# A change to a kernel

A Trainium2 kernel in raw Bass. Each change is traced through the code before it is run; then its result is given, and at the end why.

## The inputs

The reference program's inputs, by name, type and shape:

~~~text
x: float32 [32, 128, 256]
ctx_1024: float32 [32, 128, 256]
mask_BxS2_ik0: int32 [32, 128]
g_xattn: float32 [2]
g_ffn: float32 [2]
L0_xattn_W_Q: float32 [256, 256]
L0_xattn_b_Q: float32 [256]
L0_xattn_W_K: float32 [256, 256]
L0_xattn_b_K: float32 [256]
L0_xattn_W_V: float32 [256, 256]
L0_xattn_b_V: float32 [256]
L0_xattn_W_O: float32 [256, 256]
L0_xattn_b_O: float32 [256]
L0_ffn_router_w: float32 [256, 8]
L0_ffn_router_b: float32 [8]
L0_ffn_W1: float32 [8, 256, 1024]
L0_ffn_b1: float32 [8, 1024]
L0_ffn_W2: float32 [8, 1024, 256]
L0_ffn_b2: float32 [8, 256]
L1_xattn_Wq: float32 [256, 256]
L1_xattn_Wk: float32 [256, 256]
L1_xattn_Wv: float32 [256, 256]
L1_ffn_router_w: float32 [8, 256]
L1_ffn_w_gate: float32 [8, 512, 256]
L1_ffn_w_up: float32 [8, 512, 256]
L1_ffn_w_down: float32 [8, 256, 512]
~~~

## The kernel

This version passes the check below. Parts that the changes do not touch are left out, as marked.

~~~python
from contextlib import ExitStack
import numpy as np
import concourse.bass as bass
from concourse import mybir
F32 = mybir.dt.float32
I32 = mybir.dt.int32
U32 = mybir.dt.uint32
ACT = mybir.ActivationFunctionType
ALU = mybir.AluOpType
AX = mybir.AxisListType
B, S, D, NH, DK = 32, 128, 256, 16, 16
T = B * S
E = 8
F0, F1 = 1024, 512
G = 4
NG = B // G
TS = 256
REG = T + TS
NT = (2 * T - E) // TS + E
ROW = D + 1
W0N = 2 * F0 + 8 * D + 8
W1N = 2 * 2 * F1 + 4 * D
EPS = 1e-5
NEG = 1e9
JIT = 0.02
MAGIC = 0x5F3759DF
C_ID, C_UT, C_ONE, C_CAUS = 0, 128, 256, 384
C_IOTA = 512
C_REG = C_IOTA + 32
C_LT = C_REG + 32
C_TILE = C_LT + 64
C_TOK = C_TILE + NT
C_PAD = C_TOK + 2 * B
NC_ = C_PAD + ROW
def constants():
# ... lines 36 to 41 left out
    c[:, C_IOTA:C_IOTA + 32] = np.tile(np.arange(E), G)
    c[:, C_REG:C_REG + 32] = np.tile(np.arange(E) * REG, G)
# ... lines 44 to 52 left out
    def __init__(self, sem=None, val=None):
        self.sem, self.val, self.used = sem, val, False
class Queue:
    def __init__(self, sem):
        self.sem, self.ops = sem, []
    def __call__(self, fn, *waits):
        tok = Tok(self.sem)
        self.add(fn, waits, tok)
        return tok
    def dma(self, fn, done, *waits):
        tok = done.next()
        self.add(fn, waits, tok)
        return tok
    def add(self, fn, waits, tok):
        flat = []
        for w in waits:
            flat += [x for x in w if x is not None] if isinstance(w, (list, tuple)) else ([] if w is None else [w])
        for w in flat:
            w.used = True
        self.ops.append((fn, flat, tok))
    def number(self):
        n = 0
        for _, _, tok in self.ops:
            if tok.sem is self.sem and tok.used:
                n += 1
                tok.val = n
    def play(self, eng):
        seen = {}
        for fn, waits, tok in self.ops:
            need = {}
            for w in waits:
                if w.val > need.get(w.sem.name, (0, None))[0]:
                    need[w.sem.name] = (w.val, w.sem)
# ... lines 86 to 95 left out
    def __init__(self, sem):
        self.sem, self.n = sem, 0
    def next(self):
        self.n += 16
        return Tok(self.sem, self.n)
class Ring:
    def __init__(self, bufs):
        self.bufs, self.last, self.i = bufs, [[] for _ in bufs], -1
    def take(self):
        self.i = (self.i + 1) % len(self.bufs)
        was = self.last[self.i]
        self.last[self.i] = []
        return self.bufs[self.i], was, self.last[self.i]
def program(nc, A):
    ctx = ExitStack()
    with ctx:
        def sb(name, shape, dt=F32):
            return ctx.enter_context(nc.sbuf_tensor(name, shape, dt))
        def sem(name):
            return ctx.enter_context(nc.semaphore(name))
        def done(name):
            return Done(sem(name))
        xs_d = nc.dram_tensor("xs_scr", (E * REG, ROW), F32, kind="Internal").ap()
        ys_d = nc.dram_tensor("ys_scr", (2 * T, D), F32, kind="Internal").ap()
        xs1_d = nc.dram_tensor("xs1_scr", (E * REG, ROW), F32, kind="Internal").ap()
        ys1_d = nc.dram_tensor("ys1_scr", (2 * T, D), F32, kind="Internal").ap()
        cst = sb("cst", [128, NC_])
        X = sb("X", [128, B, D])
        KX = sb("KX", [128, 3, 2, 2, 8, 128])
        U1 = sb("U1", [128, W0N])
        U2 = sb("U2", [128, W0N])
        U3 = sb("U3", [128, 5120])
        XN = sb("XN", [128, G, D])
        XR = sb("XR", [128, 2, 2, G, ROW])
        VA = sb("VA", [128, 2, G, NH, 17])
        ON = sb("ON", [128, 2, D])
        OT = sb("OT", [128, 2, 2, 128])
        WQ = sb("WQ", [128, 2, D])
        WK = sb("WK", [128, 2, D])
        WV = sb("WV", [128, 2, D])
        WO = sb("WO", [128, 2, D])
        U4 = sb("U4", [128, 4 * ROW + 4 * D])
        MK = sb("MK", [128, 2, G, 128])
        MI = sb("MI", [128, 2, G, 128], I32)
# ... lines 140 to 145 left out
        th = sb("th", [128, 4])
        b2s = sb("b2s", [128, 2, D])
        xi = sb("xi", [128, 2, 2], I32)
        st6 = sb("st6", [128, 2, G, 6])
        mv = sb("mv", [128, 2, G, 2])
# ... lines 151 to 154 left out
        LG = sb("LG", [128, G, E])
# ... lines 156 to 158 left out
        MM = sb("MM", [128, 2, G, E])
        SEL = sb("SEL", [128, G, E])
        rt = sb("rt", [128, 8, G, E])
        PX = sb("PX", [128, G, E])
        PM = sb("PM", [128, 2, G, E])
        PF = sb("PF", [128, 2, G])
        PI = sb("PI", [128, 2, 2, G], I32)
        GA = sb("GA", [128, 2, 2, B])
        CR = sb("CR", [128, B + 1, E])
        tl = sb("tl", [128, 4, E])
        tli = sb("tli", [128, 2, E], I32)
        tlm = sb("tlm", [128, E, E])
        tge = sb("tge", [128, NT, E])
        tv = sb("tv", [128, 4, NT])
        tvi = sb("tvi", [128, 2, NT], I32)
        pdi = sb("pdi", [128, E], I32)
        QT = U1[:, 0:2048].rearrange("p (r t n) -> p r t n", r=2, t=2)
        KT = U1[:, 2048:4096].rearrange("p (r t n) -> p r t n", r=2, t=2)
        XT = U2[:, 0:1024].rearrange("p (t n) -> p t n", t=2)
        CT = U2[:, 1024:2048].rearrange("p (t n) -> p t n", t=2)
        CX = U2[:, 2048:4096].rearrange("p (r g d) -> p r g d", r=2, g=G)
        PB = U3[:, 0:3072].rearrange("p (r h k) -> p r h k", r=3, h=8)
        PT = U3[:, 3072:5120].rearrange("p (r h k) -> p r h k", r=2, h=8)
        HB = U3[:, 0:4096].rearrange("p (r f n) -> p r f n", r=2, f=8)
        FX = U3[:, 4096:5120].rearrange("p (r t n) -> p r t n", r=2, t=2)
        YL = U4[:, 0:8 * D].rearrange("p (r k d) -> p r k d", r=4, k=2)
        xt = U4[:, 0:4 * ROW].rearrange("p (r a d) -> p r a d", r=2, a=2)
        yo = U4[:, 4 * ROW:4 * ROW + 4 * D].rearrange("p (r a d) -> p r a d", r=2, a=2)
        PS = [ctx.enter_context(nc.psum_tensor(f"ps{i}", [128, 512], F32)) for i in range(8)]
        pe, dve, act, pool = (Queue(sem(n)) for n in ("s_pe", "s_dve", "s_act", "s_pool"))
        sp = Queue(sem("s_sp"))
        ident = cst[:, C_ID:C_ID + 128]
        d_w = done("d_w")
        d_ctx = [done(f"d_ctx{i}") for i in range(2)]
        d_mi = [done(f"d_mi{i}") for i in range(2)]
        d_k = [done(f"d_k{i}") for i in range(3)]
        d_yl = [done(f"d_yl{i}") for i in range(4)]
        d_sc = [done(f"d_sc{i}") for i in range(2)]
        d_fw = [done(f"d_fw{i}") for i in range(2)]
        d_fx = [done(f"d_fx{i}") for i in range(2)]
        d_fy = [done(f"d_fy{i}") for i in range(2)]
        d_pad = done("d_pad")
        d_w2 = done("d_w2")
        d_out = done("d_out")
        d_reg = done("d_reg")
        tw = []
        def load(dst, src, d=d_w):
            tw.append(sp.dma(lambda e: e.dma_start(dst, src), d))
        load(cst[:, :], A["consts"])
        xin = A["x"].rearrange("b s d -> s b d")
        load(X[:, 0:G, :], xin[:, 0:G, :])
        for w, n in ((WQ, "W_Q"), (WK, "W_K"), (WV, "W_V"), (WO, "W_O")):
            load(w[:, :, :], A["L0_xattn_" + n].rearrange("(t p) n -> p t n", p=128))
        for i, n in enumerate(("b_Q", "b_K")):
            load(bqk[:, i, :], A["L0_xattn_" + n])
        load(bv[:, :], A["L0_xattn_b_V"].partition_broadcast(128))
        load(bo[:, :], A["L0_xattn_b_O"].partition_broadcast(128))
        load(rw[:, 0, :, :], A["rw0"].rearrange("(t p) n -> p t n", p=128))
        load(rw[:, 1, :, :], A["rw1"].rearrange("(t p) n -> p t n", p=128))
        load(rb[:, :], A["L0_ffn_router_b"].partition_broadcast(128))
        load(gt[:, 0:2], A["g_xattn"].partition_broadcast(128))
        load(gt[:, 2:4], A["g_ffn"].partition_broadcast(128))
# ... lines 221 to 232 left out
        o_ring = Ring([PS[5]])
        def mm(out, lhsT, rhs, first, last):
            return lambda e: e.matmul(out, lhsT, rhs, start=first, stop=last)
        last = {}
        def users(key):
            return last.setdefault(key, [])
        def fresh(key):
            was = last.get(key, [])
            last[key] = []
            return was
        def layernorm_scale(r, t_stats):
            v, y, a, b = (rs[:, r, i, :] for i in range(4))
            t0 = dve(lambda e: e.tensor_scalar(v, mv[:, r, :, 1], EPS, None, ALU.add), t_stats, fresh(("rs", r)))
            t1 = dve(lambda e: e.tensor_scalar(rsi[:, r, 0, :], v.bitcast(I32), 1, None, ALU.arith_shift_right), t0)
            t2 = dve(lambda e: e.tensor_scalar(rsi[:, r, 1, :], rsi[:, r, 0, :], -1.0, float(MAGIC), ALU.mult, ALU.add), t1)
            cur, tc = rsi[:, r, 1, :].bitcast(F32), t2
            for n in range(4):
                ta = pool(lambda e, c=cur: e.tensor_tensor(a, c, c, ALU.mult), tc)
                tb = pool(lambda e: e.tensor_tensor(b, a, v, ALU.mult), ta)
                tb = pool(lambda e: e.tensor_scalar(b, b, -0.5, 1.5, ALU.mult, ALU.add), tb)
                tc = pool(lambda e, c=cur: e.tensor_tensor(y, c, b, ALU.mult), tb)
                cur = y
            return y, tc
        def attention_phase(L, t_ysc):
# ... lines 257 to 280 left out
            def load_ctx(g):
                r = g % 2
                stage[("ctx", g)] = sp.dma(lambda e: e.dma_start(
                    CX[:, r], A["ctx_1024"].rearrange("b s d -> s b d")[:, g * G:(g + 1) * G, :]), d_ctx[r], fresh(("cx", r)))
                if L == 1:
                    stage[("mi", g)] = sp.dma(lambda e: e.dma_start(
                        MI[:, r], A["mask_BxS2_ik0"][g * G:(g + 1) * G, :].rearrange("b s -> (b s)").partition_broadcast(128)
                        .rearrange("p (b s) -> p b s", b=G)), d_mi[r], fresh(("mi", r)))
            def prep_ln(g):
# ... lines 290 to 305 left out
                if L == 1:
# ... lines 307 to 311 left out
                    stage[("mk", g)] = pool(lambda e: e.tensor_tensor(MK[:, r], MK[:, r], ca, ALU.add), ta)
            def transposed(dst, src, waits_src, waits_dst):
                out = []
                for t in range(2):
                    bank, was, now = misc.take()
                    for j in range(G):
                        tp = pe(lambda e, j=j, t=t, bank=bank: e.transpose(bank[:, j * 128:(j + 1) * 128], src[:, j, t * 128:(t + 1) * 128], ident),
                                waits_src, was, t_load)
                    ta = act(lambda e, t=t, bank=bank: e.activation(dst[:, t], bank[:, :], ACT.Copy), tp, waits_dst)
                    now.append(ta)
                    out.append(ta)
                return tp, out
            def prep_t(g):
                tp, ta = transposed(XT, XN[:, :, :], t_ln1[g], fresh("xt"))
                users("xn").append(tp)
                stage[("xt", g)] = ta
            def prep_ct(g):
                r = g % 2
                tp, ta = transposed(CT, CX[:, r], [stage[("ctx", g)]], fresh("ct"))
                users(("cx", r)).append(tp)
                stage[("ct", g)] = ta
            def proj(dst, W, src, t_src, waits_dst, bias, scale):
                out = []
                for m in range(2):
# ... lines 336 to 338 left out
                    if L == 0:
                        ta = act(lambda e, m=m, bank=bank: e.activation(dst[:, m], bank[:, :], ACT.Identity, bias=bias[:, m:m + 1], scale=scale), tp, waits_dst, t_bq)
                    else:
                        ta = act(lambda e, m=m, bank=bank: e.activation(dst[:, m], bank[:, :], ACT.Copy, scale=scale), tp, waits_dst)
                    now.append(ta)
                    out.append(ta)
                return tp, out
            def prep_q(g):
                tp, ta = proj(QT[:, g % 2], WQ, XT, stage[("xt", g)], fresh(("qt", g % 2)), bqk[:, 0, :], 0.25)
                users("xt").append(tp)
                t_q[g] = ta
            def prep_k(g):
                r = g % 2
                tp, ta = proj(KT[:, r], WK, CT, stage[("ct", g)], fresh(("kt", r)), bqk[:, 1, :], 1.0)
                stage[("kt", g)] = ta
            def spread_k(g, h):
                r = g % 2
                v = (g * 2 + h) % 3
                w = fresh(("kx", v))
                for m in range(2):
                    for j in range(8):
                        tk = sp.dma(lambda e, m=m, j=j: e.dma_start(
                            KX[16 * j:16 * j + 16, v, :, m, j, :],
                            KT[16 * j:16 * j + 16, r, m, h * 256:h * 256 + 256].rearrange("p (b k) -> p b k", b=2)),
                            d_k[v], stage[("kt", g)], w, t_kz)
                users(("kt", r)).append(tk)
                t_k[(g, h)] = tk
            def prep_v(g, h):
# ... lines 367 to 383 left out
                if h == 1:
                    users("ct").append(tp)
            def scores(u):
                b, m = u // 2, u % 2
                g, j = b // G, b % G
                v = (b // 2) % 3
                (b0, b1), was, now = s_ring.take()
                for i, bank in enumerate((b0, b1)):
                    ts = pe(mm(bank[:, :], QT[:, g % 2, m, j * 128:(j + 1) * 128],
                               KX[:, v, b % 2, m, 4 * i:4 * i + 4, :].rearrange("p h k -> p (h k)"), True, True),
                            was, t_q[g], t_k[(g, j // 2)], t_kz)
                users(("kx", v)).append(ts)
                users(("qt", g % 2)).append(ts)
                pb = u % 3
                wp = fresh(("pb", pb))
                tm = []
                mr = u % 2
                halves = [bk[:, :].rearrange("p (h k) -> p h k", h=4) for bk in (b0, b1)]
                td = []
                if L == 1:
                    mk = MK[:, g % 2, j:j + 1, :].to_broadcast([128, 4, 128])
                    for i in range(2):
                        td.append(dve(lambda e, i=i: e.tensor_tensor(PB[:, pb, 4 * i:4 * i + 4], halves[i], mk, ALU.add),
                                      ts, wp, stage[("mk", g)]))
                    users(("mk", g % 2)).append(td[-1])
                    now.extend(td)
                    tmx = dve(lambda e: e.tensor_reduce(mx[:, mr], PB[:, pb], AX.X, ALU.max), td, fresh(("mx", mr)))
                    tsb = [dve(lambda e: e.tensor_tensor(PB[:, pb], PB[:, pb], mx[:, mr, :, None].to_broadcast([128, 8, 128]), ALU.subtract), tmx)]
                else:
                    tmx = [dve(lambda e, i=i: e.tensor_reduce(mx[:, mr, 4 * i:4 * i + 4], halves[i], AX.X, ALU.max), ts, fresh(("mx", mr)) if i == 0 else None)
                           for i in range(2)]
                    tsb = [dve(lambda e, i=i: e.tensor_tensor(PB[:, pb, 4 * i:4 * i + 4], halves[i],
                                                              mx[:, mr, 4 * i:4 * i + 4, None].to_broadcast([128, 4, 128]), ALU.subtract),
                               tmx[i], wp) for i in range(2)]
                    now.extend(tsb)
                users(("mx", mr)).extend(tsb)
                t_m[u] = tsb
            def probs(u):
                pb = u % 3
                t_p[u] = act(lambda e: e.activation(PB[:, pb], PB[:, pb], ACT.Exp), t_m[u])
            def turn(u, i):
                pb, pr = u % 3, u % 2
                bank, was, now = pt_ring.take()
                for h in range(4):
                    tp = pe(lambda e, h=h: e.transpose(bank[:, h * 128:(h + 1) * 128], PB[:, pb, 4 * i + h], ident), was, t_p[u])
                users(("pb", pb)).append(tp)
                ta = act(lambda e: e.activation(PT[:, pr, 4 * i:4 * i + 4].rearrange("p h k -> p (h k)"), bank[:, :], ACT.Copy),
                         tp, fresh(("pt", pr)) if i == 0 else None)
                now.append(ta)
                t_pt[(u, i)] = ta
# ... lines 434 to 463 left out
            def turn_o(b):
                if L == 1:
                    return
                r = b % 2
                bank, was, now = misc.take()
                for t in range(2):
                    tp = pe(lambda e, t=t: e.transpose(bank[:, t * 128:(t + 1) * 128], ON[:, r, t * 128:(t + 1) * 128], ident),
                            was, stage[("on", b)])
                users(("on", r)).append(tp)
                ta = act(lambda e: e.activation(OT[:, r].rearrange("p t n -> p (t n)"), bank[:, 0:256], ACT.Copy), tp, fresh(("ot", r)))
                now.append(ta)
                stage[("ot", b)] = ta
            def out_proj(b):
                if L == 1:
                    return
                r = b % 2
                bank, was, now = misc.take()
                for t in range(2):
                    tp = pe(mm(bank[:, 0:256], OT[:, r, t, :], WO[:, t], t == 0, t == 1), was, stage[("ot", b)])
                users(("ot", r)).append(tp)
                t3 = dve(lambda e: e.scalar_tensor_tensor(X[:, b], bank[:, 0:256], gate_x, X[:, b], ALU.mult, ALU.add), tp, stage[("xb", b)])
                now.append(t3)
                t_xup[b] = t3
            def stats2(b):
                j = b % G
                t1 = dve(lambda e: e.bn_stats(st6[:, 1, j], X[:, b]), t_xup[b], fresh(("st", 1, j)))
                t2 = dve(lambda e: e.bn_aggr(mv[:, 1, j], st6[:, 1, j]), t1, fresh(("mv", 1, j)))
                stage[("st2", b)] = t2
            def norm2(g):
                y, ty = layernorm_scale(1, [stage[("st2", g * G + j)] for j in range(G)])
                r = g % 2
                tl_ = []
                wx = fresh(("xr", r))
                for j in range(G):
                    b = g * G + j
                    for k in range(2):
                        tl_.append(pool(lambda e, b=b, j=j, k=k: e.tensor_scalar(
                            XR[:, r, k, j, 0:D], X[:, b], mv[:, 1, j, 0:1], y[:, j:j + 1], ALU.subtract, ALU.mult), ty, wx))
                for k in range(2):
                    tl_.append(pool(lambda e, k=k: e.tensor_scalar(XR[:, r, k, :, D:D + 1].rearrange("p g o -> p (g o)"),
                                                                   cst[:, C_TOK + k * B + g * G:C_TOK + k * B + (g + 1) * G], 1.0, None, ALU.mult), wx, t_load))
                for j in range(G):
                    users(("mv", 1, j)).extend(tl_[0:2 * G])
                users(("rs", 1)).extend(tl_[0:2 * G])
                stage[("xr", g)] = tl_
            def logits(g):
                r = g % 2
                tp, ta = transposed(XT, XR[:, r, 0, :, 0:D], stage[("xr", g)], fresh("xt"))
                users(("xr", r)).append(tp)
                stage[("xt2", g)] = ta
            def logits2(g):
                bank, was, now = misc.take()
                for j in range(G):
                    for t in range(2):
                        tp = pe(mm(bank[:, j * E:(j + 1) * E], XT[:, t, j * 128:(j + 1) * 128], rw[:, L, t, :], t == 0, t == 1),
                                was, stage[("xt2", g)], t_load)
                users("xt").append(tp)
                lb = bank[:, 0:G * E].rearrange("p (g e) -> p g e", g=G)
                if L == 0:
                    t = dve(lambda e: e.tensor_tensor(LG[:, :, :], lb, rb[:, None, :].to_broadcast([128, G, E]), ALU.add), tp, fresh("lg"), t_load)
                else:
                    t = dve(lambda e: e.tensor_copy(LG[:, :, :], lb), tp, fresh("lg"))
                now.append(t)
                stage[("lg", g)] = t
            def route(g):
                t = stage[("lg", g)]
                tm = [dve(lambda e, j=j: e.max(m8[:, j], LG[:, j]), t) for j in range(G)]
                ti = [dve(lambda e, j=j: e.max_index(i8[:, j], m8[:, j], LG[:, j]), tm[j]) for j in range(G)]
                tf = dve(lambda e: e.tensor_copy(i8f[:, :, :].rearrange("p k g -> p g k"), i8[:, :, 0:2]), ti)
                io = cst[:, C_IOTA:C_IOTA + 32].rearrange("p (g e) -> p g e", g=G)
                tk = [dve(lambda e, k=k: e.tensor_tensor(MM[:, k], io, i8f[:, k, :, None].to_broadcast([128, G, E]), ALU.is_equal), tf, fresh(("mm", k)))
                      for k in range(2)]
# ... lines 536 to 571 left out
            def rank(g):
# ... lines 573 to 582 left out
                t1 = dve(lambda e: e.tensor_tensor(PX[:, :, :], bank[:, 0:32].rearrange("p (g e) -> p g e", g=G), CR[:, g * G:(g + 1) * G], ALU.add), tc)
                now.append(t1)
                t2 = dve(lambda e: e.tensor_tensor(PX[:, :, :], PX[:, :, :], cst[:, C_REG:C_REG + 32].rearrange("p (g e) -> p g e", g=G), ALU.add), t1)
                t3 = [dve(lambda e, k=k: e.tensor_tensor(PM[:, k], MM[:, k], PX[:, :, :], ALU.mult), t2) for k in range(2)]
                users(("mm", 0)).append(t3[0])
                users(("mm", 1)).append(t3[1])
                t4 = dve(lambda e: e.tensor_reduce(PF[:, :, :], PM[:, :, :, :], AX.X, ALU.add), t3)
                r = g % 2
                t5 = dve(lambda e: e.tensor_copy(PI[:, r], PF[:, :, :]), t4, fresh(("pi", r)))
                for k in range(2):
                    for j in range(G):
                        ts = pool.dma(lambda e, k=k, j=j: e.indirect_dma_start(
                            xsd, bass.IndirectOffsetOnAxis(ap=PI[:, r, k, j:j + 1], axis=0), XR[:, r, k, j, :], None),
                            d_sc[r], t5, stage[("xr", g)])
                users(("xr", r)).append(ts)
                users(("pi", r)).append(ts)
                t_scat.append(ts)
            t_cr = [dve(lambda e: e.memset(CR[:, 0], 0.0))]
            NU = 2 * B
            work = {}
            def at(slot, fn, *a):
                work.setdefault(slot, []).append((fn, a))
            for g in range(NG):
# ... lines 606 to 628 left out
                at(e0 + 4, rank, g)
            first, end = min(work), max(work)
            for s in range(first, end + 1):
                if 0 <= s < NU:
                    turn(s, 0)
                if -2 <= s < NU - 2:
                    if s == -2 or s >= -1:
                        scores(s + 2)
                        probs_u = s + 2
                else:
                    probs_u = None
                if 0 <= s < NU:
                    turn(s, 1)
                if probs_u is not None:
                    probs(probs_u)
                for fn, a in work.get(s, []):
                    fn(*a)
                if 0 <= s < NU:
                    weighted(s)
            return t_scat[-2:], t_cr[-1], [t_xup[b] for b in range(B)]
        def tile_list(L, t_scat, t_cr):
            n = CR[:, B]
            xsd = (xs_d, xs1_d)[L]
            t1 = dve(lambda e: e.tensor_scalar(tli[:, 0], n, float(TS - 1), None, ALU.add), t_cr)
            t2 = dve(lambda e: e.tensor_scalar(tli[:, 1], tli[:, 0], 8, None, ALU.arith_shift_right), t1)
            t3 = dve(lambda e: e.tensor_copy(tl[:, 0], tli[:, 1]), t2)
            lt = cst[:, C_LT:C_LT + 64].rearrange("p (a b) -> p a b", a=E)
            t4 = dve(lambda e: e.tensor_tensor(tlm[:, :, :], tl[:, 0:1, :].to_broadcast([128, E, E]), lt, ALU.mult), t3)
            t5 = dve(lambda e: e.tensor_reduce(tl[:, 1], tlm[:, :, :], AX.X, ALU.add), t4)
            t6 = dve(lambda e: e.tensor_scalar(tl[:, 2], tl[:, 1], -1.0, None, ALU.add), t5)
            ti = cst[:, C_TILE:C_TILE + NT]
            t7 = dve(lambda e: e.tensor_scalar(tv[:, 0], ti, tl[:, 2, E - 1:E], None, ALU.min), t6)
            t8 = dve(lambda e: e.tensor_tensor(tge[:, :, :], tv[:, 0, :, None].to_broadcast([128, NT, E]),
                                               tl[:, 1:2, :].to_broadcast([128, NT, E]), ALU.is_ge), t7)
# ... lines 663 to 671 left out
            t18 = dve(lambda e: e.tensor_copy(pdi[:, :], tl[:, 3]), t17)
            pad = cst[:, C_PAD:C_PAD + ROW]
            tp = []
            for x in range(E):
                def put(e, x=x):
                    v = e.value_load(pdi[0:1, x:x + 1], min_val=0, max_val=E * REG - TS)
                    return e.dma_start(xsd[bass.ds(v, TS), :].rearrange("(a p) d -> p a d", a=2),
                                       pad[:, None, :].to_broadcast([128, 2, ROW]))
                tp.append(sp.dma(put, d_pad, t18, t_scat, t_load))
            return t16, tp
        def moe_phase(L, t_scat, t_cr, t_idle):
            xsd, ysd = (xs_d, xs1_d)[L], (ys_d, ys1_d)[L]
            t_tl, t_pad = tile_list(L, t_scat, t_cr)
            WB = [U1, U2]
            WN = (W0N, W1N)[L]
            wsrc = A[("wpack0", "wpack1")[L]]
            NF = (8, 4)[L]
            h_ring = Ring([PS[0], PS[1], PS[2], PS[3]])
            y_ring = Ring([PS[4], PS[5]])
            x_ring = Ring([PS[6], PS[7]])
            t_wt, t_xl, t_xT, t_b2 = {}, {}, {}, {}
            t_ys = []
            def fetch(i):
                r = i % 2
                def w(e):
                    v = e.value_load(tvi[0:1, 0, i:i + 1], min_val=0, max_val=E - 1)
                    return e.dma_start(WB[r][:, 0:WN], wsrc[bass.ds(v, 1)].rearrange("e p n -> p (e n)"))
                t_wt[i] = [sp.dma(w, d_fw[r], t_tl, fresh(("w", r)), t_idle)]
                if L == 0:
                    def w2(e):
                        v = e.value_load(tvi[0:1, 0, i:i + 1], min_val=0, max_val=E - 1)
                        return e.dma_start(b2s[:, r], A["L0_ffn_b2"][bass.ds(v, 1)].rearrange("e n -> (e n)").partition_broadcast(128))
                    t_wt[i].append(sp.dma(w2, d_fw[r], t_tl, fresh(("b2", r))))
                def xl(e):
                    v = e.value_load(tvi[0:1, 1, i:i + 1], min_val=0, max_val=E * REG - TS)
                    return e.dma_start(xt[:, r], xsd[bass.ds(v, TS), :].rearrange("(a p) d -> p a d", a=2))
                t_xl[i] = sp.dma(xl, d_fx[r], t_tl, t_pad, t_scat, fresh(("xtile", r)))
            def turn_x(i):
                r = i % 2
                bank, was, now = x_ring.take()
                for t in range(2):
                    for a in range(2):
                        tp = pe(lambda e, t=t, a=a: e.transpose(bank[:, t * 256 + a * 128:t * 256 + (a + 1) * 128],
                                                               xt[:, r, a, t * 128:(t + 1) * 128], ident), was, t_xl[i], t_idle)
                ta = dve(lambda e: e.tensor_copy(FX[:, r].rearrange("p t n -> p (t n)"), bank[:, :]), tp, fresh(("fx", r)), t_idle)
                now.append(ta)
                t_xT[i] = ta
                ti = dve(lambda e: e.tensor_copy(xi[:, r], xt[:, r, :, D]), t_xl[i], fresh(("xi", r)))
                users(("xtile", r)).extend([tp, ti])
                stage_xi[i] = ti
            stage_xi = {}
            def hidden(i):
                r = i % 2
                Wt = WB[r]
                out = []
                wh = fresh(("hb", r))
                if L == 0:
                    W1 = Wt[:, 0:2 * F0].rearrange("p (t f) -> p t f", t=2)
                    b1 = Wt[:, 2 * F0 + 8 * D:2 * F0 + 8 * D + 8]
                    for f in range(8):
                        if f % 2 == 0:
                            bank, was, now = h_ring.take()
                        o = bank[:, (f % 2) * 256:(f % 2) * 256 + 256]
                        for t in range(2):
                            tp = pe(mm(o, W1[:, t, f * 128:(f + 1) * 128], FX[:, r, t], t == 0, t == 1),
                                    was if f % 2 == 0 else None, t_wt[i], t_xT[i])
                        if f % 2 == 1:
                            for ff in (f - 1, f):
                                oo = bank[:, (ff % 2) * 256:(ff % 2) * 256 + 256]
                                if (f // 2) % 2 == 0:
                                    ta = act(lambda e, ff=ff, oo=oo: e.activation(HB[:, r, ff], oo, ACT.Relu, bias=b1[:, ff:ff + 1]), tp, wh, t_wt[i])
                                else:
                                    ta = dve(lambda e, ff=ff, oo=oo: e.tensor_scalar(HB[:, r, ff], oo, b1[:, ff:ff + 1], 0.0, ALU.add, ALU.max), tp, wh, t_wt[i])
                                now.append(ta)
                                out.append(ta)
                else:
                    WG = Wt[:, 0:2 * F1].rearrange("p (t f) -> p t f", t=2)
                    WU = Wt[:, 2 * F1:4 * F1].rearrange("p (t f) -> p t f", t=2)
                    for f in range(4):
                        bank, was, now = h_ring.take()
                        for z, W_ in enumerate((WG, WU)):
                            for t in range(2):
                                tp = pe(mm(bank[:, z * 256:z * 256 + 256], W_[:, t, f * 128:(f + 1) * 128], FX[:, r, t], t == 0, t == 1),
                                        was, t_wt[i], t_xT[i])
                        ta = act(lambda e, f=f, bank=bank: e.activation(HB[:, r, f], bank[:, 0:256], ACT.Silu), tp, wh)
                        tb = dve(lambda e, f=f, bank=bank: e.tensor_tensor(HB[:, r, f], HB[:, r, f], bank[:, 256:512], ALU.mult), ta)
                        now.append(tb)
                        out.append(tb)
                users(("fx", r)).append(tp)
                return out
            def down(i, t_h):
                r = i % 2
                Wt = WB[r]
                o2 = (2 * F0, 4 * F1)[L]
                W2 = Wt[:, o2:o2 + NF * D].rearrange("p (f n) -> p f n", f=NF)
                bank, was, now = y_ring.take()
                for a in range(2):
                    for f in range(NF):
                        tp = pe(mm(bank[:, a * 256:(a + 1) * 256], HB[:, r, f, a * 128:(a + 1) * 128], W2[:, f], f == 0, f == NF - 1),
                                was, t_h[f] if a == 0 else None)
                users(("hb", r)).append(tp)
                users(("w", r)).append(tp)
                wy = fresh(("yo", r))
                yv = bank[:, :].rearrange("p (a n) -> p a n", a=2)
                if L == 0:
                    ta = dve(lambda e: e.tensor_tensor(yo[:, r], yv, b2s[:, r:r + 1, :].to_broadcast([128, 2, D]), ALU.add), tp, wy, t_wt[i])
                    users(("b2", r)).append(ta)
                else:
                    ta = dve(lambda e: e.tensor_copy(yo[:, r], yv), tp, wy)
                now.append(ta)
                for a in range(2):
                    ts = pool.dma(lambda e, a=a: e.indirect_dma_start(
                        ysd, bass.IndirectOffsetOnAxis(ap=xi[:, r, a:a + 1], axis=0), yo[:, r, a, :], None,
                        bounds_check=2 * T - 1, oob_is_err=False), d_fy[r], ta, stage_xi[i], t_ys[-1] if t_ys else None)
                users(("yo", r)).append(ts)
                users(("xi", r)).append(ts)
                t_ys.append(ts)
            fetch(0)
            turn_x(0)
            for i in range(NT):
                if i + 1 < NT:
                    fetch(i + 1)
                th_ = hidden(i)
                if i + 1 < NT:
                    turn_x(i + 1)
                down(i, th_)
            return t_ys[-2:]
        t_wl1 = []
        sc, cr, xu = attention_phase(0, None)
        def idle():
            return [Tok(q.sem) for q in ()]
        def everything(*qs):
            out = []
            for q in qs:
                for _, _, tok in reversed(q.ops):
                    if tok.sem is q.sem:
                        out.append(tok)
                        break
            return out
        ya = moe_phase(0, sc, cr, everything(pe, act, dve))
        tail = everything(pe, act, dve, pool)
        for w, n in ((WQ, "Wq"), (WK, "Wk"), (WV, "Wv")):
            t_wl1.append(sp.dma(lambda e, w=w, n=n: e.dma_start(w[:, :, :], A["L1_xattn_" + n].rearrange("(t p) n -> p t n", p=128)), d_w2, xu))
        for key in (("cx", 0), ("cx", 1), "xt", "ct", ("qt", 0), ("qt", 1), ("kt", 0), ("kt", 1), ("pb", 0), ("pb", 1), ("pb", 2), ("pt", 0), ("pt", 1)):
            users(key).extend(tail)
        for ring in (misc, s_ring, pt_ring, o_ring):
            for l in ring.last:
                l.extend(tail)
        sc, cr, xu = attention_phase(1, ya)
        for r in range(4):
            users(("xtile", r % 2)).extend(users(("yl", r)))
            users(("yo", r % 2)).extend(users(("yl", r)))
        ya = moe_phase(1, sc, cr, everything(pe, act, dve))
        oview = A["out"].rearrange("b s d -> s b d")
        ysv = ys1_d.rearrange("(k b p) d -> p b k d", k=2, p=128)
        outs = []
        for b in range(B):
            r = b % 4
            ty = sp.dma(lambda e, b=b, r=r: e.dma_start(YL[:, r], ysv[:, b]), d_yl[r], ya, fresh(("yl", r)))
            t1 = dve(lambda e, b=b, r=r: e.tensor_scalar(YL[:, r, 0], YL[:, r, 0], GA[:, 1, 0, b:b + 1], None, ALU.mult), ty)
            t2 = dve(lambda e, b=b, r=r: e.scalar_tensor_tensor(YL[:, r, 0], YL[:, r, 1], GA[:, 1, 1, b:b + 1], YL[:, r, 0], ALU.mult, ALU.add), t1)
            t3 = dve(lambda e, b=b, r=r: e.scalar_tensor_tensor(X[:, b], YL[:, r, 0], th[:, 3:4], X[:, b], ALU.mult, ALU.add), t2)
            users(("yl", r)).append(t3)
            outs.append(t3)
        to = None
        for g in range(NG):
            to = act.dma(lambda e, g=g: e.dma_start(oview[:, g * G:(g + 1) * G, :], X[:, g * G:(g + 1) * G, :]), d_out, outs[(g + 1) * G - 1])
        to.used = True
# ... lines 840 to 843 left out
        def _(e):
            sp.play(e)
        @block.gpsimd
        def _(e):
            pool.play(e)
        @block.scalar
        def _(e):
            act.play(e)
            e.wait_ge(d_out.sem, d_out.n)
        @block.vector
        def _(e):
            dve.play(e)
        @block.tensor
        def _(e):
            pe.play(e)
def kernel(**inputs):
# ... lines 860 to 864 left out
    def rows(w):
        e, k, n = w.shape
        return w.reshape(e, k // 128, 128, n).transpose(0, 2, 1, 3).reshape(e, 128, -1)
    def flip(w):
        return w.transpose(0, 2, 1)
# ... lines 870 to 886 left out
    for n, a in data.items():
        a = _np.ascontiguousarray(a)
        arrays[f"in_{n}"] = a
        aps[n] = nc.dram_tensor(f"in_{n}", a.shape, _mybir.dt.from_np(a.dtype), kind="ExternalInput").ap()
    aps["out"] = nc.dram_tensor("out_0", (B, S, D), _mybir.dt.float32, kind="ExternalOutput").ap()
# ... lines 892 to 895 left out
~~~

## The check

Each version is built for the chip and then run in the instruction-level simulator with its race detector on. The run must end, and the outputs must be finite and agree with the reference within bounds. A version can fail by a data race, a semaphore race, a deadlock, NaN or inf, wrong values, a read of memory that it has not written, or a refusal by the build. The simulator fills memory that was never written with NaN and refuses most reads of bytes that still belong to an earlier tile.

## Change 1, to the kernel above

~~~diff
--- before.py
+++ after.py
@@ -3,6 +3,7 @@
 import concourse.bass as bass
 from concourse import mybir
 F32 = mybir.dt.float32
+F32R = mybir.dt.float32r
 I32 = mybir.dt.int32
 U32 = mybir.dt.uint32
 ACT = mybir.ActivationFunctionType
@@ -121,12 +122,13 @@
         ys1_d = nc.dram_tensor("ys1_scr", (2 * T, D), F32, kind="Internal").ap()
         cst = sb("cst", [128, NC_])
         X = sb("X", [128, B, D])
-        KX = sb("KX", [128, 3, 2, 2, 8, 128])
+        KXR = sb("KXR", [128, 3 * 4096], F32R)
+        XS = sb("XS", [128, 2, 512], F32R)
         U1 = sb("U1", [128, W0N])
         U2 = sb("U2", [128, W0N])
         U3 = sb("U3", [128, 5120])
         XN = sb("XN", [128, G, D])
-        XR = sb("XR", [128, 2, 2, G, ROW])
+        XR = sb("XR", [128, 2, G, ROW])
         VA = sb("VA", [128, 2, G, NH, 17])
         ON = sb("ON", [128, 2, D])
         OT = sb("OT", [128, 2, 2, 128])
@@ -172,6 +174,11 @@
         tv = sb("tv", [128, 4, NT])
         tvi = sb("tvi", [128, 2, NT], I32)
         pdi = sb("pdi", [128, E], I32)
+        KX = KXR[:, :].bitcast(F32).rearrange("p (r b m h k) -> p r b m h k", r=3, b=2, m=2, h=8)
+        WH = KXR[:, 0:4096]
+        WL = KXR[:, 4096:8192]
+        HH = KXR[:, 8192:10240].rearrange("p (f n) -> p f n", f=8)
+        HL = KXR[:, 10240:12288].rearrange("p (f n) -> p f n", f=8)
         QT = U1[:, 0:2048].rearrange("p (r t n) -> p r t n", r=2, t=2)
         KT = U1[:, 2048:4096].rearrange("p (r t n) -> p r t n", r=2, t=2)
         XT = U2[:, 0:1024].rearrange("p (t n) -> p t n", t=2)
@@ -180,7 +187,6 @@
         PB = U3[:, 0:3072].rearrange("p (r h k) -> p r h k", r=3, h=8)
         PT = U3[:, 3072:5120].rearrange("p (r h k) -> p r h k", r=2, h=8)
         HB = U3[:, 0:4096].rearrange("p (r f n) -> p r f n", r=2, f=8)
-        FX = U3[:, 4096:5120].rearrange("p (r t n) -> p r t n", r=2, t=2)
         YL = U4[:, 0:8 * D].rearrange("p (r k d) -> p r k d", r=4, k=2)
         xt = U4[:, 0:4 * ROW].rearrange("p (r a d) -> p r a d", r=2, a=2)
         yo = U4[:, 4 * ROW:4 * ROW + 4 * D].rearrange("p (r a d) -> p r a d", r=2, a=2)
@@ -493,14 +499,14 @@
                 y, ty = layernorm_scale(1, [stage[("st2", g * G + j)] for j in range(G)])
                 r = g % 2
                 tl_ = []
-                wx = fresh(("xr", r))
+                wx = fresh("xr")
                 for j in range(G):
                     b = g * G + j
                     for k in range(2):
                         tl_.append(pool(lambda e, b=b, j=j, k=k: e.tensor_scalar(
-                            XR[:, r, k, j, 0:D], X[:, b], mv[:, 1, j, 0:1], y[:, j:j + 1], ALU.subtract, ALU.mult), ty, wx))
+                            XR[:, k, j, 0:D], X[:, b], mv[:, 1, j, 0:1], y[:, j:j + 1], ALU.subtract, ALU.mult), ty, wx))
                 for k in range(2):
-                    tl_.append(pool(lambda e, k=k: e.tensor_scalar(XR[:, r, k, :, D:D + 1].rearrange("p g o -> p (g o)"),
+                    tl_.append(pool(lambda e, k=k: e.tensor_scalar(XR[:, k, :, D:D + 1].rearrange("p g o -> p (g o)"),
                                                                    cst[:, C_TOK + k * B + g * G:C_TOK + k * B + (g + 1) * G], 1.0, None, ALU.mult), wx, t_load))
                 for j in range(G):
                     users(("mv", 1, j)).extend(tl_[0:2 * G])
@@ -508,8 +514,8 @@
                 stage[("xr", g)] = tl_
             def logits(g):
                 r = g % 2
-                tp, ta = transposed(XT, XR[:, r, 0, :, 0:D], stage[("xr", g)], fresh("xt"))
-                users(("xr", r)).append(tp)
+                tp, ta = transposed(XT, XR[:, 0, :, 0:D], stage[("xr", g)], fresh("xt"))
+                users("xr").append(tp)
                 stage[("xt2", g)] = ta
             def logits2(g):
                 bank, was, now = misc.take()
@@ -592,9 +598,9 @@
                 for k in range(2):
                     for j in range(G):
                         ts = pool.dma(lambda e, k=k, j=j: e.indirect_dma_start(
-                            xsd, bass.IndirectOffsetOnAxis(ap=PI[:, r, k, j:j + 1], axis=0), XR[:, r, k, j, :], None),
+                            xsd, bass.IndirectOffsetOnAxis(ap=PI[:, r, k, j:j + 1], axis=0), XR[:, k, j, :], None),
                             d_sc[r], t5, stage[("xr", g)])
-                users(("xr", r)).append(ts)
+                users("xr").append(ts)
                 users(("pi", r)).append(ts)
                 t_scat.append(ts)
             t_cr = [dve(lambda e: e.memset(CR[:, 0], 0.0))]
@@ -632,15 +638,11 @@
                 if 0 <= s < NU:
                     turn(s, 0)
                 if -2 <= s < NU - 2:
-                    if s == -2 or s >= -1:
-                        scores(s + 2)
-                        probs_u = s + 2
-                else:
-                    probs_u = None
+                    scores(s + 2)
                 if 0 <= s < NU:
                     turn(s, 1)
-                if probs_u is not None:
-                    probs(probs_u)
+                if -1 <= s < NU - 1:
+                    probs(s + 1)
                 for fn, a in work.get(s, []):
                     fn(*a)
                 if 0 <= s < NU:
@@ -686,11 +688,14 @@
             WN = (W0N, W1N)[L]
             wsrc = A[("wpack0", "wpack1")[L]]
             NF = (8, 4)[L]
+            O2 = (2 * F0, 4 * F1)[L]
             h_ring = Ring([PS[0], PS[1], PS[2], PS[3]])
-            y_ring = Ring([PS[4], PS[5]])
             x_ring = Ring([PS[6], PS[7]])
-            t_wt, t_xl, t_xT, t_b2 = {}, {}, {}, {}
+            t_wt, t_xl, t_xT, t_b2, t_xi = {}, {}, {}, {}, {}
             t_ys = []
+            t_up, t_dn = {}, {}
+            up = [(x, x + O2 // 2) for x in (0, O2 // 2)]
+            dn = [(x, x + NF * D // 2) for x in (O2, O2 + NF * D // 2)]
             def fetch(i):
                 r = i % 2
                 def w(e):
@@ -706,6 +711,16 @@
                     v = e.value_load(tvi[0:1, 1, i:i + 1], min_val=0, max_val=E * REG - TS)
                     return e.dma_start(xt[:, r], xsd[bass.ds(v, TS), :].rearrange("(a p) d -> p a d", a=2))
                 t_xl[i] = sp.dma(xl, d_fx[r], t_tl, t_pad, t_scat, fresh(("xtile", r)))
+            def split(i, part, hi, waits):
+                a, b = part
+                src = WB[i % 2][:, a:b]
+                if hi is act:
+                    th_ = act(lambda e: e.activation(WH[:, a:b], src, ACT.Copy), t_wt[i], waits)
+                else:
+                    th_ = pool(lambda e: e.tensor_scalar(WH[:, a:b], src, 1.0, None, ALU.mult), t_wt[i], waits)
+                tl_ = dve(lambda e: e.tensor_tensor(WL[:, a:b], src, WH[:, a:b].bitcast(F32), ALU.subtract), th_)
+                users(("w", i % 2)).append(tl_)
+                return tl_
             def turn_x(i):
                 r = i % 2
                 bank, was, now = x_ring.take()
@@ -713,87 +728,104 @@
                     for a in range(2):
                         tp = pe(lambda e, t=t, a=a: e.transpose(bank[:, t * 256 + a * 128:t * 256 + (a + 1) * 128],
                                                                xt[:, r, a, t * 128:(t + 1) * 128], ident), was, t_xl[i], t_idle)
-                ta = dve(lambda e: e.tensor_copy(FX[:, r].rearrange("p t n -> p (t n)"), bank[:, :]), tp, fresh(("fx", r)), t_idle)
-                now.append(ta)
-                t_xT[i] = ta
+                ta = act(lambda e: e.activation(XS[:, 0], bank[:, :], ACT.Copy), tp, fresh("fx"), t_idle)
+                tb = dve(lambda e: e.tensor_tensor(XS[:, 1], bank[:, :], XS[:, 0].bitcast(F32), ALU.subtract), ta)
+                now.append(tb)
+                t_xT[i] = tb
                 ti = dve(lambda e: e.tensor_copy(xi[:, r], xt[:, r, :, D]), t_xl[i], fresh(("xi", r)))
                 users(("xtile", r)).extend([tp, ti])
-                stage_xi[i] = ti
-            stage_xi = {}
+                t_xi[i] = ti
+            def product(o, parts, first, last, *waits):
+                (wh, wl), (xh, xl) = parts
+                pe(mm(o, wh, xh, first, False), *waits)
+                pe(mm(o, wh, xl, False, False))
+                return pe(mm(o, wl, xh, False, last))
+            def up_parts(i, z, t, f):
+                r = i % 2
+                c = z * 2 * F1 + t * (F0, F1)[L] + f * 128
+                return ((WH[:, c:c + 128], WL[:, c:c + 128]),
+                        (XS[:, 0, t * 256:t * 256 + 256], XS[:, 1, t * 256:t * 256 + 256]))
             def hidden(i):
                 r = i % 2
-                Wt = WB[r]
                 out = []
                 wh = fresh(("hb", r))
                 if L == 0:
-                    W1 = Wt[:, 0:2 * F0].rearrange("p (t f) -> p t f", t=2)
-                    b1 = Wt[:, 2 * F0 + 8 * D:2 * F0 + 8 * D + 8]
-                    for f in range(8):
-                        if f % 2 == 0:
-                            bank, was, now = h_ring.take()
-                        o = bank[:, (f % 2) * 256:(f % 2) * 256 + 256]
-                        for t in range(2):
-                            tp = pe(mm(o, W1[:, t, f * 128:(f + 1) * 128], FX[:, r, t], t == 0, t == 1),
-                                    was if f % 2 == 0 else None, t_wt[i], t_xT[i])
-                        if f % 2 == 1:
-                            for ff in (f - 1, f):
-                                oo = bank[:, (ff % 2) * 256:(ff % 2) * 256 + 256]
-                                if (f // 2) % 2 == 0:
-                                    ta = act(lambda e, ff=ff, oo=oo: e.activation(HB[:, r, ff], oo, ACT.Relu, bias=b1[:, ff:ff + 1]), tp, wh, t_wt[i])
-                                else:
-                                    ta = dve(lambda e, ff=ff, oo=oo: e.tensor_scalar(HB[:, r, ff], oo, b1[:, ff:ff + 1], 0.0, ALU.add, ALU.max), tp, wh, t_wt[i])
-                                now.append(ta)
-                                out.append(ta)
+                    b1 = WB[r][:, 2 * F0 + 8 * D:2 * F0 + 8 * D + 8]
+                    for f in range(0, NF, 2):
+                        bank, was, now = h_ring.take()
+                        for ff in (f, f + 1):
+                            for t in range(2):
+                                tp = product(bank[:, (ff - f) * 256:(ff - f) * 256 + 256], up_parts(i, 0, t, ff),
+                                             t == 0, t == 1, was, t_up[i][t], t_xT[i])
+                        for ff in (f, f + 1):
+                            ta = act(lambda e, ff=ff, f=f, bank=bank: e.activation(HB[:, r, ff], bank[:, (ff - f) * 256:(ff - f) * 256 + 256],
+                                                                                  ACT.Relu, bias=b1[:, ff:ff + 1]), tp, wh, t_wt[i])
+                            users(("w", r)).append(ta)
+                        now.append(ta)
+                        out.append(parts_of_h(r, f, ta))
                 else:
-                    WG = Wt[:, 0:2 * F1].rearrange("p (t f) -> p t f", t=2)
-                    WU = Wt[:, 2 * F1:4 * F1].rearrange("p (t f) -> p t f", t=2)
-                    for f in range(4):
+                    for f in range(NF):
                         bank, was, now = h_ring.take()
-                        for z, W_ in enumerate((WG, WU)):
+                        for z in range(2):
                             for t in range(2):
-                                tp = pe(mm(bank[:, z * 256:z * 256 + 256], W_[:, t, f * 128:(f + 1) * 128], FX[:, r, t], t == 0, t == 1),
-                                        was, t_wt[i], t_xT[i])
+                                tp = product(bank[:, z * 256:z * 256 + 256], up_parts(i, z, t, f), t == 0, t == 1,
+                                             was, t_up[i][z], t_xT[i])
                         ta = act(lambda e, f=f, bank=bank: e.activation(HB[:, r, f], bank[:, 0:256], ACT.Silu), tp, wh)
                         tb = dve(lambda e, f=f, bank=bank: e.tensor_tensor(HB[:, r, f], HB[:, r, f], bank[:, 256:512], ALU.mult), ta)
                         now.append(tb)
-                        out.append(tb)
-                users(("fx", r)).append(tp)
+                        if f % 2:
+                            out.append(parts_of_h(r, f - 1, tb))
+                users("fx").append(tp)
+                t_hid[i] = tp
                 return out
+            t_hid, t_down = {}, {}
+            def parts_of_h(r, f, t_h):
+                w = t_down.get("last")
+                th_ = pool(lambda e: e.tensor_scalar(HH[:, f:f + 2], HB[:, r, f:f + 2], 1.0, None, ALU.mult), t_h, w)
+                tl_ = dve(lambda e: e.tensor_tensor(HL[:, f:f + 2], HB[:, r, f:f + 2], HH[:, f:f + 2].bitcast(F32), ALU.subtract), th_)
+                users(("hb", r)).append(tl_)
+                return tl_
             def down(i, t_h):
                 r = i % 2
-                Wt = WB[r]
-                o2 = (2 * F0, 4 * F1)[L]
-                W2 = Wt[:, o2:o2 + NF * D].rearrange("p (f n) -> p f n", f=NF)
-                bank, was, now = y_ring.take()
+                was = fresh("y")
+                t_half = []
+                for f in range(NF):
+                    for a in range(2):
+                        hs = slice(a * 128, a * 128 + 128)
+                        c = O2 + f * D
+                        tp = product(PS[4 + a][:, 0:D], ((HH[:, f, hs], HL[:, f, hs]), (WH[:, c:c + D], WL[:, c:c + D])),
+                                     f == 0, f == NF - 1, was, t_h[f // 2], t_dn[i][f // (NF // 2)])
+                    if f % (NF // 2) == NF // 2 - 1:
+                        t_half.append(tp)
+                t_down[i] = t_half
+                t_down["last"] = tp
+                wy = fresh(("yo", r))
                 for a in range(2):
-                    for f in range(NF):
-                        tp = pe(mm(bank[:, a * 256:(a + 1) * 256], HB[:, r, f, a * 128:(a + 1) * 128], W2[:, f], f == 0, f == NF - 1),
-                                was, t_h[f] if a == 0 else None)
-                users(("hb", r)).append(tp)
-                users(("w", r)).append(tp)
-                wy = fresh(("yo", r))
-                yv = bank[:, :].rearrange("p (a n) -> p a n", a=2)
-                if L == 0:
-                    ta = dve(lambda e: e.tensor_tensor(yo[:, r], yv, b2s[:, r:r + 1, :].to_broadcast([128, 2, D]), ALU.add), tp, wy, t_wt[i])
-                    users(("b2", r)).append(ta)
-                else:
-                    ta = dve(lambda e: e.tensor_copy(yo[:, r], yv), tp, wy)
-                now.append(ta)
-                for a in range(2):
+                    if L == 0:
+                        ta = dve(lambda e, a=a: e.tensor_tensor(yo[:, r, a], PS[4 + a][:, 0:D], b2s[:, r], ALU.add), tp, wy, t_wt[i])
+                        users(("b2", r)).append(ta)
+                    else:
+                        ta = act(lambda e, a=a: e.activation(yo[:, r, a], PS[4 + a][:, 0:D], ACT.Copy), tp, wy)
+                    users("y").append(ta)
                     ts = pool.dma(lambda e, a=a: e.indirect_dma_start(
                         ysd, bass.IndirectOffsetOnAxis(ap=xi[:, r, a:a + 1], axis=0), yo[:, r, a, :], None,
-                        bounds_check=2 * T - 1, oob_is_err=False), d_fy[r], ta, stage_xi[i], t_ys[-1] if t_ys else None)
+                        bounds_check=2 * T - 1, oob_is_err=False), d_fy[r], ta, t_xi[i], t_ys[-1] if t_ys else None)
                 users(("yo", r)).append(ts)
                 users(("xi", r)).append(ts)
                 t_ys.append(ts)
+            users("y").extend(t_idle)
             fetch(0)
+            fetch(1)
+            t_up[0] = [split(0, p, act, t_idle) for p in up]
             turn_x(0)
             for i in range(NT):
-                if i + 1 < NT:
-                    fetch(i + 1)
+                t_dn[i] = [split(i, p, pool, t_down[i - 1][h] if i else t_idle) for h, p in enumerate(dn)]
                 th_ = hidden(i)
                 if i + 1 < NT:
+                    t_up[i + 1] = [split(i + 1, p, act, t_hid[i]) for p in up]
                     turn_x(i + 1)
+                if i + 2 < NT:
+                    fetch(i + 2)
                 down(i, th_)
             return t_ys[-2:]
         t_wl1 = []
@@ -817,6 +849,8 @@
         for ring in (misc, s_ring, pt_ring, o_ring):
             for l in ring.last:
                 l.extend(tail)
+        for r in range(3):
+            users(("kx", r)).append(pool(lambda e, r=r: e.memset(KX[:, r], 0.0), tail))
         sc, cr, xu = attention_phase(1, ya)
         for r in range(4):
             users(("xtile", r % 2)).extend(users(("yl", r)))
~~~

### Trace

1. The hunks, in order.
- `F32R` is added.
- `KX` becomes an F32 view of `KXR` (12288 float32r); `XS` [128,2,512] is new; `XR` loses its `r` axis.
- `WH`, `WL`, `HH`, `HL` alias `KXR` at 0, 4096, 8192, 10240; `FX` goes.
- `norm2`, `logits`, `rank` use the single key `"xr"`.
- `probs` moves from `s + 2` to `s + 1`.
- `y_ring` goes; `O2`, `up`, `dn` are added.
- `split` writes `WH`, `WL` from `WB[r]`; `turn_x` writes `XS`.
- `hidden` and `down` use three matmuls per product; `down` uses `PS[4]`, `PS[5]`.
- The tile loop issues `fetch(i + 2)` before `down(i)`.
- Three Pool memsets re-zero `KX` before layer 1.

2. Space. `KX` was 3·2·2·8·128 = 12288 words, the same as `KXR`. `XS` adds 1024 words and `XR` drops 2056. The total falls by 4128 bytes per partition.

3. Operands. Pool touches only SBUF in `split`, `parts_of_h` and the memsets. Each VectorE subtract or add has at most one PSUM input. The Trainium skill, "DMA: Bandwidth & Descriptors", states that a float32r destination always casts and needs the GpSimd queue. `spread_k` issues from `sp`, but through the F32 view `KX`, so both sides carry F32. Whether the build accepts engine writes of float32r, or F32 writes into a float32r tensor, the Trainium skill does not say. That stays an open risk.

4. `probs`. At s = -2 `scores(0)` runs and no `probs` does. At s = -1, `scores(1)` and `probs(0)` run, so `t_p[0]` exists for `turn(0, 0)` at s = 0. At s = 62, `probs(63)` reads `t_m[63]`, set at s = 61. `scores(s + 2)` takes `fresh(("pb", pb))`, which holds the transposes of `turn(s - 1, ·)`, since (s+2)%3 = (s-1)%3. All 64 units are covered.

5. Single `XR`. `norm2(g + 1)` waits on `fresh("xr")`, which holds the `logits(g)` transpose and the last scatter of `rank(g)` (`d_sc[r]` at a full multiple of 128) provided both were traced earlier. The `at(...)` schedule that decides this is left out.

6. Aliasing of `KXR`. Do the first expert writes wait for attention's reads of `KX`? `split(0, p, act, t_idle)` and `split(0, p, pool, t_idle)` wait on the last PE, ACT and DVE instructions. The Trainium skill, "TensorE: Matmul & The Clock Gate", states that matmuls start and end in program order, so the last PE token covers the `scores` matmuls. At i = 0 `parts_of_h` has `w = None`, but it waits on `t_h`, an ACT result that follows the matmuls gated by `t_up[0]`, which follow `t_idle`. The memsets wait on `tail`, and `spread_k` picks them up through `fresh(("kx", v))`; `scores` waits on `t_k`. This chain holds.

7. Index ranges. L = 0: `up` = (0,1024), (1024,2048); `c = t*1024 + f*128` lies in part t, matching `t_up[i][t]`. `dn` = (2048,3072), (3072,4096); `c = 2048 + f*256` for f = 0..7 ends at 4096, part f//4. L = 1: `c = z*1024 + t*512 + f*128` lies in part z; `dn` = (2048,2560), (2560,3072), part f//2. `t_h[f // 2]` has 4 and 2 entries. Every column read is written by a `split` of the same tile.

8. Reuse of the single hi/lo buffers. `t_up[i + 1]` waits on `t_hid[i]`, the last matmul of `hidden(i)`. `t_dn[i]` waits on `t_down[i - 1][h]`. `HH` waits on `t_down["last"]`, and `HL` follows through `th_`. `XS[:, 0]` waits on `fresh("fx")`, holding `hidden(i)`'s `tp`; `XS[:, 1]` follows `ta`. Each overwrite has its reader behind it.

9. PSUM. In `turn_x` the DVE read of the bank waits on the ACT read `ta`, and `now` gets `tb`. In `hidden` both Relu reads are on ACT and wait for the bank's last matmul. The two groups of one bank run one after the other, each with `start` on its first matmul only. In `down` the interleaved groups a = 0, 1 sit in separate banks, and `fresh("y")` holds both evacuations of the previous tile. No collision is found.

10. `fetch(i + 2)`, weights and rows. `fresh(("w", r))` at iteration i holds the `split` tokens of tile i and the Relu reads of `b1`, all traced before the call. `fresh(("xtile", r))` holds `turn_x(i)`'s `tp` and `ti`. `xi[:, r]` is rewritten by `turn_x(i + 2)` in iteration i + 1, after `down(i)` has registered its scatter. These three are guarded.

11. `fetch(i + 2)`, bias. For L = 0 it also issues `e.dma_start(b2s[:, r], ...)` with waits `t_tl, fresh(("b2", r))`. The reader is in `down(i)`: `e.tensor_tensor(yo[:, r, a], PS[4 + a][:, 0:D], b2s[:, r], ALU.add), tp, wy, t_wt[i]`, and only there is `users(("b2", r)).append(ta)` executed. Is the reader registered when the overwrite is traced?
- Passing order: `fetch(i + 1)` came after `down(i - 1)`, same slot, so the list held that reader.
- New order, i = 0: `fetch(2)` runs before `down(0)`. `fresh(("b2", 0))` is empty. The DMA for tile 2 goes out right after the weight DMA, whose waits end at the Relus of `hidden(0)`.
- `down(0)`'s add waits on `tp`, on `wy` (empty) and on `d_fw[0]` ≥ 32, the value of tile 0's loads. Tile 2's loads take `d_fw[0]` to 64, and nothing in `down(0)` waits for that.
- A path from the add to the DMA would need a DVE token from the add on among the `sp` waits, directly or through another engine that had waited for it; the add is traced later than the DMA, so none exists. No path leads from the DMA to the add either: the first wait on 64 appears in `split(2, ...)` in iteration 1, after the add.
- i = 19: `fetch(21)` waits on `down(17)`'s adds, not `down(19)`'s. NT = (8192 − 8)//256 + 8 = 39; the last case is i = 36, `fetch(38)`.
The DMA write of `b2s[:, 0]` and the DVE read of it are unordered in the first tile of layer 0.

12. Is the `d_fw[0]` ≥ 32 wait itself ambiguous? ACT waits for 32 in `split(0, ...)`, and `fetch(2)` is issued behind later ACT tokens, so 32 is reached only by tile 0's two DMAs. The wait is met by one set of increments. Layer 1 has no `b2s` load and is free of the fault.

13. Weighing. A build refusal over float32r would come earliest, but no printed line or stated rule establishes it. The `XR` order rests on omitted lines. The missing order on `b2s[:, r]` follows from the printed lines, exists on every schedule and is met at tile 0 of the first expert phase. Wrong biases would follow only at the final comparison. The forecast is a data race between `fetch(2)`'s bias DMA and `down(0)`'s add.

Verdict before the run: it fails with a data race (chance of passing: 3 in 100).

### Result

The version failed with a data race.

~~~text
RaceCondition: Single-core race (core 0)
READ(b2s) without proper synchronization with prior op WRITE(b2s) that updates d_fw0 to 64, but this READ only waited on d_fw0 >= 32. The prior op is SDMA packets on HWDGE queue of SP (qSPDynamicHW) engines 0,1,2,3,4,5,6,7,8,9,10,11,12,13,14,15 (#301 on engine 0).
Prior Instruction I-592 :  SP DMACopy out=[dt.float32@b2s_set:[[512, 128], [1, 256]], R64[SP_bcreg0_lo:SP_bcreg0_hi]] in=[dt.float32@in_L0_ffn_b2_set:R[SP_tmp_590][[0, 128], [1, 256]], R64[SP_bcreg0_lo:SP_bcreg0_hi]] queue=qSPDynamicHW mode=Copy oob_is_err=True cce_op=AluOpType.bypass single_packet=False ant_dge_precooked=True  update:S[d_fw0]+=16
Current Instruction I-11398 : DVE TensorTensor wait:S[d_fw0]>=32 out=[dt.float32@U4_set+1028:[[2052, 128], [1, 256]]] in=[dt.float32@ps4_set:[[512, 128], [1, 256]], dt.float32@b2s_set:[[512, 128], [1, 256]]] op=AluOpType.add  update:S[s_dve]++1
~~~

## Trying a fix

Step 11 found it: `fetch(2)` writes `b2s[:, 0]` (I-592, `d_fw0` to 64), while the add of `down(0)` (I-11398) waited only for 32. A repair must register both adds under `("b2", r)` first; calling `down(i, th_)` before `fetch(i + 2)` does so for every tile.

~~~diff
--- before.py
+++ after.py
@@ -825,7 +825,7 @@
                     t_up[i + 1] = [split(i + 1, p, act, t_hid[i]) for p in up]
                     turn_x(i + 1)
+                down(i, th_)
                 if i + 2 < NT:
                     fetch(i + 2)
-                down(i, th_)
             return t_ys[-2:]
         t_wl1 = []
~~~

The bias DMA now waits for both adds on its slot. Its weight DMA may still raise `d_fw[0]` before the add waits, but it follows splits that already waited for 32. Only the `sp` queue changes, every wait still names an earlier operation, and no memory is added, so no deadlock should appear. The remaining risks are the layer 1 reuse of `KXR`, left-out lines, and the accuracy of the high and low float32r products, none yet reached. Chance of passing: 82 in 100.

The patched version passed the check.

The run confirms that this order passes; nothing was run on a chip. The patch cures the fault and keeps the prefetch two tiles ahead. In layer 0 `xl` for tile i + 2 stands behind the bias DMA in the `sp` queue, so it now also waits for the adds of `down(i)`; the weight DMA does not. Tracing the bias load alone after `down(i, th_)` would free `xl` of that wait. Registering both adds first is what a two-slot `b2s` needs, and not the only repair: with a third bias slot, `fetch(i + 2)` before `down(i)` would overwrite a slot last read in `down(i - 1)`, which is already registered (not run).

## Why change 1 failed

The deciding rule comes from the code: `fresh(key)` returns only readers already traced, so an overwrite waits for no reader that is traced after it. In the passing kernel `fetch(i + 1)` came after `down(i - 1)`, the last reader of the bias slot that it fills.

A chip could be harmed too. The Trainium skill, "Trainium Architecture — The Big Picture", states that only semaphores order the engines, so tile i can add tile i + 2's bias, which is wrong wherever the two tiles' experts differ (not run).

The trace in hindsight. Step 11 decided it and holds. Step 6 calls `t_h` an ACT result, which is true only of layer 0: in layer 1 it is the VectorE product `tb`, which waits for the ACT result `ta`, so the step's conclusion stands. Step 5 rested on the left-out `at(...)` schedule and said so; the patched version keeps the single `XR` and the simulator raised no race there. The doubt of steps 3 and 13 is settled for the build: it accepted the float32r writes and the F32 view `KX`, since the failing version ran. The patched version's pass adds that the outputs of the split products agree with the reference within bounds in the simulator. How those operands behave on a chip was not run. The trace named no second fault, and the patched version's run showed none.

To carry over. When a prefetch is moved from one tile ahead to two with two-slot buffers, list every buffer that the fetch function writes and check that each one's last reader for the current tile is registered before `fresh` is called for the overwrite. With the prefetch two tiles ahead, a two-slot buffer read only in the tile's last stage, such as a bias, needs its load traced after that stage, or else one more slot.
